# A change to a kernel

A Trainium2 kernel in raw Bass. Each change is traced through the code before it is run; then its result is given, and at the end why.

## The inputs

From the reference program:

~~~python
kernel_name = 'mk_gnn_preln_d1_gnn_r32_5bd920'
_drawn_inputs = setup_inputs
def setup_inputs(seed: int=0):
    np.random.seed(seed)
    _w = jnp.asarray
    def _rec_inputs():
        import jax
        import jax.numpy as jnp
        _gk = jax.random.key(seed)
        x = -0.0005121 + 1.001 * jax.random.normal(jax.random.fold_in(_gk, 1), (3125, 64), jnp.float32)
        _s = jax.random.randint(jax.random.fold_in(_gk, 2), (25000,), 0, 3125, jnp.int32)
        _d = jax.random.randint(jax.random.fold_in(_gk, 3), (25000,), 0, 3125, jnp.int32)
        _loop = jnp.arange(3125, dtype=jnp.int32)
        src = jnp.concatenate([_s, _d, _loop])
        dst = jnp.concatenate([_d, _s, _loop])
        _o = jnp.argsort(dst, stable=True)
        src = src[_o]
        dst = dst[_o]
        edge_attr_3 = 0.000669165 + 0.999965 * jax.random.normal(jax.random.fold_in(_gk, 11), (53125, 3), jnp.float32)
        return (x, src, dst, edge_attr_3)
    x, src, dst, edge_attr_3 = _rec_inputs()
    def _L0_gnn_setup():
        import jax, jax.numpy as jnp
        import numpy as np
        N_NODES = 50000
        N_EDGES = 25000
        IN_NF = 64
        HID_NF = 64
        OUT_NF = 64
        def _linear_init(key, fan_in, fan_out):
            kw, kb = jax.random.split(key)
            bound = 1.0 / np.sqrt(fan_in)
            W = jax.random.uniform(kw, (fan_in, fan_out), jnp.float32, -bound, bound)
            b = jax.random.uniform(kb, (fan_out,), jnp.float32, -bound, bound)
            return (W, b)
        key = jax.random.key(seed)
        ks = jax.random.split(key, 9)
        h = jax.random.normal(ks[0], (N_NODES, IN_NF), jnp.float32)
        edges_index = jax.random.randint(ks[1], (2, N_EDGES), 0, N_NODES, jnp.int64)
        coord_diff = jax.random.normal(ks[2], (N_EDGES, 3), jnp.float32)
        We1, be1 = _linear_init(ks[3], 2 * IN_NF + 1, HID_NF)
        We2, be2 = _linear_init(ks[4], HID_NF, HID_NF)
        Wa, ba = _linear_init(ks[5], HID_NF, 1)
        Wn1, bn1 = _linear_init(ks[6], HID_NF + IN_NF, HID_NF)
        Wn2, bn2 = _linear_init(ks[7], HID_NF, OUT_NF)
        return {'h': h, 'edges_index': edges_index, 'coord_diff': coord_diff, 'We1': We1, 'be1': be1, 'We2': We2, 'be2': be2, 'Wa': Wa, 'ba': ba, 'Wn1': Wn1, 'bn1': bn1, 'Wn2': Wn2, 'bn2': bn2}
    _L0_gnn_all = _L0_gnn_setup()
    _L0_gnn_in = {k: v for k, v in _L0_gnn_all.items() if k in ('We1', 'be1', 'We2', 'be2', 'Wa', 'ba', 'Wn1', 'bn1', 'Wn2', 'bn2')}
    del _L0_gnn_all
    return {'x': x, 'src': src, 'dst': dst, 'edge_attr_3': edge_attr_3, 'L0_gnn_We1': _L0_gnn_in['We1'], 'L0_gnn_be1': _L0_gnn_in['be1'], 'L0_gnn_We2': _L0_gnn_in['We2'], 'L0_gnn_be2': _L0_gnn_in['be2'], 'L0_gnn_Wa': _L0_gnn_in['Wa'], 'L0_gnn_ba': _L0_gnn_in['ba'], 'L0_gnn_Wn1': _L0_gnn_in['Wn1'], 'L0_gnn_bn1': _L0_gnn_in['bn1'], 'L0_gnn_Wn2': _L0_gnn_in['Wn2'], 'L0_gnn_bn2': _L0_gnn_in['bn2']}
def setup_inputs(seed=0):
    import zlib
    import numpy as np
    out = dict(_drawn_inputs(seed))
    spreads = {}
    factors = {'edge_attr_3': 200.0,
     'L0_gnn_be1': 200.0,
     'L0_gnn_Wa': 8.0,
     'L0_gnn_bn1': 3.535,
     'L0_gnn_be2': 47.144,
     'L0_gnn_We1': 8.0}
    for name, (base, spread) in spreads.items():
        noise = np.random.default_rng([zlib.crc32(name.encode()), seed]).standard_normal(out[name].shape)
        drawn = base * np.exp(spread * noise) if base else spread * noise
        out[name] = jnp.asarray(drawn.astype(out[name].dtype))
    for name, factor in factors.items():
        out[name] = (out[name] * factor).astype(out[name].dtype)
    return out
~~~

## The kernel

This version passes the check below. Parts that the changes do not touch are left out, as marked.

~~~python
import concourse.bass as bass
from concourse import mybir
from contextlib import ExitStack
import math
def graph_layer(nc, x, src, dst, edge_attr, We1, be1, We2, be2, Wa, ba, Wn1, bn1, Wn2, bn2, out):
    f32 = mybir.dt.float32
    i32 = mybir.dt.int32
    u32 = mybir.dt.uint32
    i16 = mybir.dt.int16
    bf16 = mybir.dt.bfloat16
    ALU = mybir.AluOpType
    ACT = mybir.ActivationFunctionType
    AX = mybir.AxisListType
    NODES, F = x.shape
    EDGES = src.shape[0]
    P = 128
    TILES = 4
    CH = TILES * P
    CHUNKS = -(-EDGES // CH)
    FULL = EDGES // CH
    REST = EDGES - FULL * CH
    SLOTS = 8
    ROUNDS = CHUNKS // SLOTS
    LEAD = 6
    WIN = 112
    NP = 125
    NB = NODES // NP
    SPARE = 3136
    ROWS = SPARE + P
    ACCS = 2
    PER_ACC = TILES // ACCS
    EPS = 1e-5
    GROUP = 4
    GROUPS = [range(g, min(g + GROUP, NB)) for g in range(0, NB, GROUP)]
    PARTS = 3
    PF = PARTS * F
    DENSE = [2, 5, 7]
    DENSE_LEAD = 3
    EDGE_BASE = 3.0
    EARLY = 4
    SPLIT = 96
    assert NP * NB == NODES and ROUNDS * SLOTS == CHUNKS and CHUNKS <= P and FULL == CHUNKS - 1
    assert NODES + WIN <= ROWS and NODES < SPARE and (ROWS * F) % P == 0
    cuts = [len(DENSE) * NB * w // SLOTS for w in range(SLOTS + 1)]
    shares = [[(i, max(lo, i * NB) - i * NB, min(hi, (i + 1) * NB) - i * NB) for i in range(len(DENSE))
               if max(lo, i * NB) < min(hi, (i + 1) * NB)] for lo, hi in zip(cuts, cuts[1:])]
    SHARE = max(hi - lo for lo, hi in zip(cuts, cuts[1:]))
    shares_before = [sum(len(v) for v in shares[:w]) for w in range(SLOTS + 1)]
    assert all(hi < NB or w == DENSE[i] for w in range(SLOTS) for i, lo, hi in shares[w])
    tiles_gathered = [(s, j) for s in range(SLOTS) if s not in DENSE for j in range(TILES)]
    cuts = [-(-len(tiles_gathered) * w // SLOTS) for w in range(SLOTS + 1)]
    gathers = [tiles_gathered[lo:hi] for lo, hi in zip(cuts, cuts[1:])]
    assert all(s <= w for w in range(SLOTS) for s, j in gathers[w])
    ctx = ExitStack()
    with ctx:
        def sb(name, shape, dt=f32):
            return ctx.enter_context(nc.sbuf_tensor(name, shape, dt))
        def pb(name, shape):
            return ctx.enter_context(nc.psum_tensor(name, shape, f32))
        def sem(name):
            return ctx.enter_context(nc.semaphore(name))
        def dram(name, shape, dt=f32):
            return nc.dram_tensor(name, shape, dt, kind="Internal").ap()
        a_table = dram("a_table", [ROWS, PF], bf16)
        b_table = dram("b_table", [ROWS, PF], bf16)
        acc = [dram(f"acc{k}", [ROWS, F]) for k in range(ACCS)]
        src_rows = dram("src_rows", [CHUNKS, CH], i16)
        dst_rows = dram("dst_rows", [CHUNKS, CH], i16)
        radial_rows = dram("radial_rows", [CHUNKS, PARTS * PARTS, CH], bf16)
        w_radial_rows = dram("w_radial_rows", [PARTS, F], bf16)
        ident = sb("ident", [P, P])
        ident_bf = sb("ident_bf", [P, P], bf16)
        ones = sb("ones", [P, P])
        table_loaded = sb("table_loaded", [NP, 1])
        weight = sb("weight", [P, 1])
        limit = sb("limit", [P, 1])
        channel = sb("channel", [P, 1])
        node_of = sb("node_of", [P, NB])
        zeros = sb("zeros", [P, ROWS * F // P])
        zeros_bf = zeros.bitcast(bf16)
        we1ab = sb("we1ab", [F, 2 * F])
        we2 = sb("we2", [F + 1, F])
        wn1 = sb("wn1", [2 * F, F])
        wn2 = sb("wn2", [F, F])
        bn2_row = sb("bn2_row", [1, F])
        w_radial = sb("w_radial", [1, 2, F])
        w_radial3 = sb("w_radial3", [1, PARTS, F], bf16)
        w_radial9 = sb("w_radial9", [PARTS * PARTS, F], bf16)
        wa = sb("wa", [P, F])
        ba_col = sb("ba_col", [P, 1])
        be1_col = sb("be1_col", [F, 1])
        bn1_col = sb("bn1_col", [F, 1])
        xs = sb("xs", [NP, NB, F])
        xc = sb("xc", [NP, NB, F])
        h = sb("h", [NP, NB, F])
        stat = sb("stat", [NP, 6, NB])
        nodesT = sb("nodesT", [2 * F, NB * NP])
        hT = nodesT[0:F, :]
        a_parts = sb("a_parts", [P, NB, PARTS, F], bf16)
        b_parts = sb("b_parts", [P, NB, PARTS, F], bf16)
        ab_left = [sb(f"ab_left{g}", [NP, GROUP, 2, F]) for g in range(2)]
        arena = sb("arena", [P, 5888])
        free = [0]
        def part(columns, dt=f32):
            at = free[0]
            free[0] += columns
            v = arena[0:CHUNKS, at:at + columns]
            return v if dt is f32 else v.bitcast(dt)
        src_i = part(CH, i32)
        dst_i = part(CH, i32)
        src_f = part(CH)
        dst_f = part(CH)
        src_h = sb("src_h", [CHUNKS, CH], i16)
        dst_h = sb("dst_h", [CHUNKS, CH], i16)
        attr = part(3 * CH).rearrange("p (e k) -> p e k", k=3)
        attr2 = part(3 * CH).rearrange("p (e k) -> p e k", k=3)
        radial = part(CH)
        radial3 = sb("radial3", [CHUNKS, PARTS, CH], bf16)
        half = SHARE * CH // 2
        dense_onehot = [arena[0:NP, d * half:(d + 1) * half].bitcast(bf16).rearrange("p (b e) -> p b e", e=CH)
                        for d in range(2)]
        spread = sb("spread", [CHUNKS, 1])
        diag = sb("diag", [CHUNKS, 2, CHUNKS])
        src_cols = sb("src_cols", [P, CHUNKS, TILES])
        dst_cols = sb("dst_cols", [P, CHUNKS, TILES])
        to_spare = sb("to_spare", [P, CHUNKS, TILES])
        worst = sb("worst", [P, 1])
        fits = sb("fits", [P, 1])
        fits_i = sb("fits_i", [1, 1], i32)
        win_row = sb("win_row", [P, CHUNKS])
        src_bc = [sb(f"src_bc{s}", [P, CH], i16) for s in range(SLOTS)]
        dst_bc = [sb(f"dst_bc{s}", [WIN, CH], i16) for s in range(SLOTS)]
        window = [sb(f"window{s}", [WIN, PARTS, F], bf16) for s in range(SLOTS)]
        onehot = [sb(f"onehot{s}", [WIN, CH], bf16) for s in range(SLOTS)]
        radial9 = [sb(f"radial9_{s}", [PARTS * PARTS, CH], bf16) for s in range(SLOTS)]
        gath = [sb(f"gath{s}", [P, TILES * PF], bf16) for s in range(SLOTS)]
        dense_src = [sb(f"dense_src{i}", [NP, CH], i16) for i in range(len(DENSE))]
        gidx_a = [sb(f"gidx_a{s}", [P, TILES], u32) for s in range(SLOTS)]
        gidx_b = [sb(f"gidx_b{s}", [P, TILES], u32) for s in range(SLOTS)]
# ... lines 140 to 151 left out
        aggs = [v[0:NP, :, :, :].rearrange("p b k f -> p (b k f)").bitcast(f32)[:, 0:NB * F]
                .rearrange("p (b f) -> p b f", f=F) for v in (a_parts, b_parts)]
        sig3 = arena[0:F, 0:NB * NP]
        final = sb("final", [P, NB * NP])
        n1 = final[0:F, :]
# ... lines 157 to 162 left out
        Y_BANKS = [*zs, *zt]
# ... lines 164 to 207 left out
        a_in = [sem(f"a_in{s}") for s in range(SLOTS)]
        dense_in = [sem(f"dense_in{i}") for i in range(len(DENSE))]
        dense_made = sem("dense_made")
        dense_used = sem("dense_used")
        dense_copied = sem("dense_copied")
# ... lines 213 to 243 left out
        def after_scatters(c):
            return 16 * PER_ACC * c
        LOADED_W = 16 * 11
        def chunk_rounds(engine, step):
            for s in range(SLOTS):
                step(0, s, s, SLOTS)
            with engine.Fori(1, ROUNDS - 1) as n:
                for s in range(SLOTS):
                    step(n, s, SLOTS, SLOTS)
            for s in range(SLOTS):
                step(ROUNDS - 1, s, SLOTS, SLOTS - 1 - s)
        def ab_psum(g):
            return zt[g % 2][0:NP, 0:len(GROUPS[g]) * 2 * F].rearrange("p (b t f) -> p b t f", t=2, f=F)
        def store_tables(engine, first, end):
            engine.wait_ge(parts_made, 2 * end)
            own = slice(GROUPS[first][0], GROUPS[end - 1][-1] + 1)
            for table, parts, done in ((a_table, a_parts, a_out), (b_table, b_parts, b_out)):
                engine.dma_start(table[0:NODES, :].rearrange("(p b) f -> p b f", b=NB)[:, own, :],
                                 parts[0:NP, own, :, :].rearrange("p b k f -> p b (k f)")).then_inc(done, 16)
        def ahead(n, s, steps):
            return n + (s + steps) // SLOTS, (s + steps) % SLOTS
        def parts_until(n, w):
            return n * shares_before[SLOTS] + shares_before[w]
        def previous(n, s):
            return (n, s - 1) if s else (n - 1, SLOTS - 1)
        block = ctx.enter_context(nc.Block())
        @block.sync
        def _(sp):
# ... lines 272 to 290 left out
            sp.dma_start(src_rows[:, :], src_h[:, :]).then_inc(rows_out, 16)
            def store_radial():
                sp.wait_ge(rows_made, 3)
                v = radial_rows.rearrange("c (i j) e -> c i j e", j=PARTS)
                for j in range(PARTS):
                    sp.dma_start(v[:, :, j, :], radial3[:, :, :]).then_inc(radial_out, 16)
            def broadcast(rows, c, n):
                return rows[bass.ds(c, 1), :].to_broadcast([n, CH])
            def load_rows(c, s):
                sp.dma_start(dst_bc[s][:, :], broadcast(dst_rows, c, WIN)).then_inc(dst_in[s], 16)
                sp.dma_start(src_bc[s][:, :], broadcast(src_rows, c, P)).then_inc(src_in[s], 16)
            def load_window(c, s):
                first = sp.value_load(dst[bass.ds(c * CH, 1)].rearrange("(a b) -> a b", a=1),
                                      min_val=0, max_val=NODES - 1)
                sp.dma_start(window[s].rearrange("p k f -> p (k f)"),
                             b_table[bass.ds(first, WIN), :]).then_inc(win_in[s], 16)
                sp.dma_start(radial9[s][:, :],
                             radial_rows[bass.ds(c, 1), :, :].rearrange("a q e -> (a q) e")).then_inc(win_in[s], 16)
            def load_dense(n, i):
                sp.dma_start(dense_src[i][:, :], broadcast(src_rows, n * SLOTS + DENSE[i], NP)).then_inc(dense_in[i], 16)
            sp.wait_ge(rows_out, 32)
            for i in range(len(DENSE)):
                load_dense(0, i)
            for s in range(SLOTS):
                load_rows(s, s)
            sp.wait_ge(w_parts_made, 1)
            sp.dma_start(w_radial_rows[:, :].rearrange("k f -> (k f)").rearrange("(a q) -> a q", a=1),
                         w_radial3[:, :, :].rearrange("a k f -> a (k f)")).then_inc(w_rows_out, 16)
            sp.wait_ge(w_rows_out, 16)
            for i in range(PARTS):
                sp.dma_start(w_radial9[PARTS * i:PARTS * (i + 1), :], w_radial_rows[:, :]).then_inc(w_rows_in, 16)
            store_radial()
            store_tables(sp, 0, EARLY)
            sp.wait_ge(radial_out, 16 * PARTS)
            sp.wait_ge(table_pads, 32)
            sp.wait_ge(b_out, 32)
            for s in range(SLOTS):
                load_window(s, s)
            with sp.Fori(0, ROUNDS - 1) as n:
                for s in range(SLOTS):
                    c = n * SLOTS + s
                    if s + 2 in DENSE:
                        sp.wait_ge(dense_made, c + 3)
                        load_dense(n + 1, DENSE.index(s + 2))
                    sp.wait_ge(z1_made, c + 1)
                    sp.wait_ge(same_made, c + 1)
                    load_rows(c + SLOTS, s)
                    load_window(c + SLOTS, s)
            for k in range(ACCS):
                sp.wait_ge(scattered[k], after_scatters(CHUNKS))
                sp.dma_start(aggs[k], acc[k][0:NODES, :].rearrange("(p b) f -> p b f", b=NB)).then_inc(aggs_in, 16)
            sp.wait_ge(result_made, len(GROUPS))
            sp.dma_start(out.rearrange("(p b) f -> p b f", b=NB), result[:, :, :]).then_inc(result_out, 16)
            sp.wait_ge(result_out, 16)
        @block.gpsimd
        def _(pool):
            nc.gpsimd.memset(ones[:, :], 1.0).then_inc(ones_made, 1)
            pool.wait_ge(ones_made, 1)
            nc.gpsimd.affine_select(out=ident[:, :], in_=ones[:, :], compare_op=ALU.is_equal, fill=0.0,
                                    base=0, pattern=[[-1, P]], channel_multiplier=1).then_inc(consts, 1)
            nc.gpsimd.iota(channel[:, :], pattern=[[0, 1]], base=0, channel_multiplier=1,
                           allow_small_or_imprecise_dtypes=True).then_inc(consts, 1)
            nc.gpsimd.iota(node_of[:, :], pattern=[[1, NB]], base=0, channel_multiplier=NB,
                           allow_small_or_imprecise_dtypes=True).then_inc(consts, 1)
            pool.wait_ge(consts, 3)
            nc.gpsimd.tensor_copy(ident_bf[:, :], ident[:, :]).then_inc(consts, 1)
            pool.wait_ge(windows_known, 2)
            all_fit = pool.value_load(fits_i[0:1, 0:1], min_val=0, max_val=1)
            pool.wait_ge(table_pads, 32)
            pool.wait_ge(a_out, 32)
            def met():
                pool.sem_inc(pool_waits, 1)
            def gather(s, j):
                nc.gpsimd.indirect_dma_start(
                    out=gath[s][:, j * PF:(j + 1) * PF], out_offset=None, in_=a_table[:, :],
                    in_offset=bass.IndirectOffsetOnAxis(ap=gidx_a[s][:, j:j + 1], axis=0)).then_inc(a_in[s], 16)
            def gather_b(s):
                with pool.If(all_fit == 0):
                    pool.wait_ge(b_out, 32)
                    for j in range(TILES):
                        nc.gpsimd.indirect_dma_start(
                            out=gath_b[s][:, j * PF:(j + 1) * PF], out_offset=None, in_=b_table[:, :],
                            in_offset=bass.IndirectOffsetOnAxis(ap=gidx_b[s][:, j:j + 1], axis=0),
                        ).then_inc(b_in[s], 16)
                with pool.Else():
                    pass
            for c in range(LEAD):
# ... lines 378 to 380 left out
                gather_b(c)
            def step(n, s, before, after):
                c = n * SLOTS + s
                ns = (s + LEAD) % SLOTS
# ... lines 385 to 387 left out
                for j in range(TILES):
                    if after >= LEAD and j in (0, 2):
                        gather(*gathers[ns][j // 2])
                    if j == 0:
                        pool.wait_ge(sidx_made, c + 1)
                        pool.wait_ge(sum_copied, c + 1)
                    if before or j >= ACCS:
                        pool.wait_ge(scattered[j % ACCS], after_scatters(c) + 16 * (j // ACCS))
                    met()
# ... lines 397 to 408 left out
        def _(act):
# ... lines 410 to 432 left out
            def take_hT(g):
                blocks = GROUPS[g]
                w = len(blocks) * NP
                act.wait_ge(hT_in_psum, g + 1)
                nc.scalar.copy(hT[:, blocks[0] * NP:blocks[0] * NP + w], zs[g % 2][0:F, 0:w]).then_inc(hT_taken, 1)
            def mid(g):
                blocks = GROUPS[g]
                act.wait_ge(left_made, g + 1)
                for t, parts in enumerate((a_parts, b_parts)):
                    last = nc.scalar.copy(parts[0:NP, blocks[0]:blocks[-1] + 1, 1, :],
                                          ab_left[g % 2][:, 0:len(blocks), t, :])
                last.then_inc(mid_made, 1)
            take_hT(0)
            for g, blocks in enumerate(GROUPS):
                if g + 1 < len(GROUPS):
                    take_hT(g + 1)
                act.wait_ge(ab_in_psum, g + 1)
                v = ab_psum(g)
                for t, parts in enumerate((a_parts, b_parts)):
                    last = nc.scalar.copy(parts[0:NP, blocks[0]:blocks[-1] + 1, 0, :], v[:, :, t, :])
                last.then_inc(hi_made, 1)
                if g:
                    mid(g - 1)
                if g == 2:
                    act.wait_ge(radial_made, 1)
                    nc.scalar.copy(radial3[:, 0, :], radial).then_inc(radial_hi, 1)
                if g == 4:
                    act.wait_ge(radial_left, 1)
                    nc.scalar.copy(radial3[:, 1, :], attr2[:, :, 0]).then_inc(radial_mid, 1)
            mid(len(GROUPS) - 1)
            store_tables(act, EARLY, len(GROUPS))
            act.wait_ge(weights_in, LOADED_W)
            def dense_copy(n, i):
                act.wait_ge(dense_used, parts_until(n, DENSE[i]) + 1)
                for j in range(0, TILES, 2):
                    last = nc.scalar.copy(gath[DENSE[i]][:, j * PF:(j + 2) * PF], zt[j // 2][:, 0:2 * PF])
                last.then_inc(dense_copied, 1)
            def dense_copies(n, w):
                if w in DENSE:
                    dense_copy(n, DENSE.index(w))
            def sigmoid1(c, s):
                act.wait_ge(z1_made, c + 1)
                nc.scalar.activation(sig1[s % 2][:, :], z1[s % 2][0:F, :], ACT.Sigmoid,
                                     bias=be1_col[:, :]).then_inc(sig1_made, 1)
            sigmoid1(0, 0)
            for w in range(DENSE_LEAD):
                dense_copies(0, w)
            def copy_sums(n, s, reused):
                c = n * SLOTS + s
                act.wait_ge(sum_made, c + 1)
                if reused:
                    for k in range(ACCS):
                        act.wait_ge(scattered[k], after_scatters(c + 2 - SLOTS))
                nc.scalar.copy(summed[s].rearrange("p t f -> p (t f)"), zs[s % 2][:, 0:TILES * (F + 1)]).then_inc(sum_copied, 1)
            def step(n, s, before, after):
                c = n * SLOTS + s
                d = s % 2
                if after:
                    sigmoid1(c + 1, s + 1)
                act.wait_ge(z2_made, c + 1)
                nc.scalar.activation(sig2[d][:, :, :].rearrange("p t f -> p (t f)"), z2[d][:, 0:TILES * F],
                                     ACT.Sigmoid).then_inc(sig2_made, 1)
                if before:
                    copy_sums(*previous(n, s), before >= SLOTS)
                if after >= DENSE_LEAD:
                    dense_copies(*ahead(n, s, DENSE_LEAD))
                act.wait_ge(logit_made, c + 1)
                nc.scalar.activation(att[d][:, :], logit[d][:, :], ACT.Sigmoid,
                                     bias=ba_col[:, :]).then_inc(att_made, 1)
                act.wait_ge(att_made, c + 1)
                for j in range(TILES):
                    last = nc.scalar.mul(message[d][:, j, 0:F], e2[d][:, j, :], att[d][:, j:j + 1])
                last.then_inc(message_made, 1)
            chunk_rounds(act, step)
            copy_sums(ROUNDS - 1, SLOTS - 1, True)
            def take_aggT(g):
                o, w = GROUPS[g][0] * NP, len(GROUPS[g]) * NP
                act.wait_ge(aggT_in_psum, g + 1)
                nc.scalar.copy(nodesT[F:2 * F, o:o + w], z1[g % 2][F:2 * F, 0:w]).then_inc(aggT_taken, 1)
            take_aggT(0)
            for g, blocks in enumerate(GROUPS):
                o, w = blocks[0] * NP, len(blocks) * NP
                if g + 1 < len(GROUPS):
                    take_aggT(g + 1)
                act.wait_ge(z3_made, g + 1)
                nc.scalar.activation(sig3[:, o:o + w], z2[g % 2][0:F, 0:w], ACT.Sigmoid,
                                     bias=bn1_col[:, :]).then_inc(sig3_made, 1)
        @block.vector
        def _(dve):
            seq = [0]
            def link(ins):
                seq[0] += 1
                ins.then_inc(dve_seq, 1)
                dve.wait_ge(dve_seq, seq[0])
            nc.vector.memset(src_i[SPLIT:CHUNKS, :], NODES).then_inc(padded, 1)
            nc.vector.memset(dst_i[SPLIT:CHUNKS, :], NODES).then_inc(padded, 1)
# ... lines 529 to 550 left out
            link(nc.vector.tensor_tensor(stat[:, 5, :], stat[:, 4, :], stat[:, 3, :], ALU.mult))
            for g, blocks in enumerate(GROUPS):
                own = slice(blocks[0], blocks[-1] + 1)
                nc.vector.scalar_tensor_tensor(
                    h[:, own, :], xc[:, own, :], 0.0,
                    stat[:, 5, own].rearrange("p (b a) -> p b a", a=1).to_broadcast([NP, len(blocks), F]),
                    ALU.max, ALU.mult).then_inc(h_made, 1)
            dve.wait_ge(weight_made, 2)
            nc.vector.tensor_scalar(limit[:, :], weight[:, :], 2.0, None, ALU.mult)
# ... lines 560 to 568 left out
            link(nc.vector.tensor_scalar(radial, dst_f, (WIN - 1) / 2.0, None, ALU.subtract))
            link(nc.vector.tensor_reduce(spread[:, :], radial[:, 1:CH], axis=AX.X, op=ALU.max,
                                         apply_absolute_value=True))
            dve.wait_ge(consts, 4)
            nc.vector.tensor_scalar(diag[:, 0, :], ident[0:CHUNKS, 0:CHUNKS], dst_f[:, 0:1], None, ALU.mult)
# ... lines 574 to 581 left out
            def radial_stage(g):
                if g == 0:
                    dve.wait_ge(attr_in, 48)
                    nc.vector.tensor_tensor(attr2, attr, attr, ALU.mult).then_inc(squares_made, 1)
                if g == 1:
                    dve.wait_ge(squares_made, 1)
                    nc.vector.tensor_reduce(radial, attr2, axis=AX.X, op=ALU.add).then_inc(radial_made, 1)
                if g == 3:
                    dve.wait_ge(radial_hi, 1)
                    nc.vector.tensor_tensor(attr2[:, :, 0], radial, radial3[:, 0, :],
                                            ALU.subtract).then_inc(radial_left, 1)
                if g == 5:
                    dve.wait_ge(radial_mid, 1)
                    nc.vector.tensor_tensor(radial3[:, 2, :], attr2[:, :, 0], radial3[:, 1, :],
                                            ALU.subtract).then_inc(rows_made, 1)
            def gather_indices(c, s):
                nc.vector.tensor_copy(gidx_b[s][:, :], dst_cols[:, bass.ds(c, 1), :].rearrange("p a t -> p (a t)"))
                nc.vector.tensor_copy(gidx_a[s][:, :],
                                      src_cols[:, bass.ds(c, 1), :].rearrange("p a t -> p (a t)")).then_inc(gidx_made, 1)
            def edge_columns():
                dve.wait_ge(spread_in_psum, 1)
                link(nc.vector.tensor_reduce(worst[:, :], z1[0][:, CHUNKS:2 * CHUNKS], axis=AX.X, op=ALU.max))
                link(nc.vector.tensor_scalar(fits[:, :], worst[:, :], (WIN - 1) / 2.0, None, ALU.is_le))
                nc.vector.tensor_copy(fits_i[0:1, 0:1], fits[0:1, 0:1]).then_inc(windows_known, 1)
                link(nc.vector.tensor_scalar(win_row[:, :], z1[0][:, 0:CHUNKS], channel[:, 0:1], 1.0, ALU.add, ALU.add))
                nc.vector.tensor_scalar(win_row[:, :], win_row[:, :], fits[:, 0:1], 1.0, ALU.mult,
                                        ALU.subtract).then_inc(windows_known, 1)
                for t, cols in enumerate((src_cols, dst_cols)):
                    dve.wait_ge(cols_in_psum, t + 1)
                    link(nc.vector.tensor_copy(cols[:, :, :].rearrange("p c t -> p t c"),
                                               z2[t][:, 0:TILES * CHUNKS].rearrange("p (t c) -> p t c", t=TILES)))
                link(nc.vector.tensor_scalar(to_spare[:, :, :].rearrange("p c t -> p (c t)"),
                                             src_cols[:, :, :].rearrange("p c t -> p (c t)"),
                                             channel[:, 0:1], -1.0, ALU.subtract, ALU.mult))
                link(nc.vector.tensor_scalar(to_spare[:, :, :].rearrange("p c t -> p (c t)"),
                                             to_spare[:, :, :].rearrange("p c t -> p (c t)"),
                                             float(SPARE), None, ALU.add))
                for c in range(SLOTS):
                    gather_indices(c, c)
            def low(g):
                blocks = GROUPS[g]
                dve.wait_ge(mid_made, g + 1)
                for t, parts in enumerate((a_parts, b_parts)):
                    own = parts[0:NP, blocks[0]:blocks[-1] + 1, :, :]
                    nc.vector.tensor_tensor(own[:, :, 2, :], ab_left[g % 2][:, 0:len(blocks), t, :], own[:, :, 1, :],
                                            ALU.subtract).then_inc(parts_made, 1)
            for g, blocks in enumerate(GROUPS):
                dve.wait_ge(hi_made, g + 1)
                if g >= 2:
                    dve.wait_ge(parts_made, 2 * (g - 1))
                for t, parts in enumerate((a_parts, b_parts)):
                    last = nc.vector.tensor_tensor(ab_left[g % 2][:, 0:len(blocks), t, :], ab_psum(g)[:, :, t, :],
                                                   parts[0:NP, blocks[0]:blocks[-1] + 1, 0, :], ALU.subtract)
                last.then_inc(left_made, 1)
                if g:
                    low(g - 1)
                radial_stage(g)
                if g == 4:
                    edge_columns()
            low(len(GROUPS) - 1)
            dve.wait_ge(weights_in, LOADED_W)
            dve.wait_ge(windows_known, 2)
            def dense_one_hots(n, w):
                at = 0
                for i, lo, hi in shares[w]:
                    if lo == 0:
                        dve.wait_ge(dense_in[i], 16 * (n + 1))
                    for b in range(lo, hi):
                        last = nc.vector.tensor_scalar(dense_onehot[w % 2][:, at, :], dense_src[i][:, :],
                                                       node_of[0:NP, b:b + 1], None, ALU.is_equal)
                        at += 1
                last.then_inc(dense_made, 1)
            def one_hot(n, s):
                c = n * SLOTS + s
                dve.wait_ge(dst_in[s], 16 * (n + 1))
                nc.vector.tensor_scalar(onehot[s][:, :], dst_bc[s][:, :], win_row[0:WIN, bass.ds(c, 1)], None,
                                        ALU.is_equal).then_inc(onehot_made, 1)
            def silu1(c, s):
                dve.wait_ge(sig1_made, c + 1)
                nc.vector.scalar_tensor_tensor(e1[s % 2][0:F, :], z1[s % 2][0:F, :], be1_col[:, 0:1],
                                               sig1[s % 2][:, :], ALU.add, ALU.mult).then_inc(e1_made, 1)
            dve.wait_ge(rows_out, 32)
            dve.wait_ge(cols_in_psum, 2)
            dense_one_hots(0, 0)
            dense_one_hots(0, 1)
            for c in range(3):
                one_hot(0, c)
            for w in range(2, DENSE_LEAD + 1):
                dve.wait_ge(dense_used, parts_until(0, w - 1))
                dense_one_hots(0, w)
                if w == 2:
                    silu1(0, 0)
            def scatter_rows(n, s):
                c = n * SLOTS + s
                dve.wait_ge(sum_copied, c + 1)
                nc.vector.scalar_tensor_tensor(shift[s % 2][:, :], summed[s][:, :, F], limit[:, 0:1],
                                               to_spare[:, bass.ds(c, 1), :].rearrange("p a t -> p (a t)"),
                                               ALU.is_gt, ALU.mult).then_inc(shift_made, 1)
                dve.wait_ge(shift_made, c + 1)
                nc.vector.tensor_tensor(sidx[s][:, :], src_cols[:, bass.ds(c, 1), :].rearrange("p a t -> p (a t)"),
                                        shift[s % 2][:, :], ALU.add).then_inc(sidx_made, 1)
            def step(n, s, before, after):
                c = n * SLOTS + s
                d = s % 2
                dve.wait_ge(src_in[s], 16 * (n + 1))
                for j in range(TILES):
                    last = nc.vector.tensor_scalar(same[d][:, j, :], src_bc[s][:, j * P:(j + 1) * P],
                                                   src_cols[:, bass.ds(c, 1), j], None, ALU.is_equal)
                last.then_inc(same_made, 1)
                if after:
                    silu1(c + 1, s + 1)
                dve.wait_ge(sig2_made, c + 1)
                nc.vector.tensor_tensor(e2[d][:, :, :].rearrange("p t f -> p (t f)"), z2[d][:, 0:TILES * F],
                                        sig2[d][:, :, :].rearrange("p t f -> p (t f)"), ALU.mult).then_inc(e2_made, 1)
                dve.wait_ge(e2_made, c + 1)
                nc.vector.tensor_tensor(ewa[d][:, :, :], e2[d][:, :, :],
                                        wa[:, :].rearrange("p (t f) -> p t f", t=1).to_broadcast([P, TILES, F]),
                                        ALU.mult).then_inc(ewa_made, 1)
                if after >= 3:
                    one_hot(*ahead(n, s, 3))
                dve.wait_ge(ewa_made, c + 1)
                nc.vector.tensor_reduce(logit[d][:, :], ewa[d][:, :, :], axis=AX.X, op=ALU.add).then_inc(logit_made, 1)
                if before:
                    scatter_rows(*previous(n, s))
                if after > DENSE_LEAD:
                    dve.wait_ge(dense_used, parts_until(*ahead(n, s, DENSE_LEAD)))
                    dense_one_hots(*ahead(n, s, DENSE_LEAD + 1))
                if after >= SLOTS:
                    gather_indices(c + SLOTS, s)
            chunk_rounds(dve, step)
            scatter_rows(ROUNDS - 1, SLOTS - 1)
            dve.wait_ge(aggs_in, 16 * ACCS)
            for g, blocks in enumerate(GROUPS):
                own = slice(blocks[0], blocks[-1] + 1)
                nc.vector.tensor_tensor(aggs[0][:, own, :], aggs[0][:, own, :], aggs[1][:, own, :],
                                        ALU.add).then_inc(agg_made, 1)
            def silu3(g):
                o, w = GROUPS[g][0] * NP, len(GROUPS[g]) * NP
                dve.wait_ge(sig3_made, g + 1)
                nc.vector.scalar_tensor_tensor(n1[:, o:o + w], z2[g % 2][0:F, 0:w], bn1_col[:, 0:1],
                                               sig3[:, o:o + w], ALU.add, ALU.mult).then_inc(n1_made, 1)
            def add_x(g):
                own = slice(GROUPS[g][0], GROUPS[g][-1] + 1)
                dve.wait_ge(y_made, g + 1)
                nc.vector.tensor_tensor(result[:, own, :],
                                        Y_BANKS[g % 4][0:NP, 0:len(GROUPS[g]) * F].rearrange("p (b f) -> p b f", f=F),
                                        xs[:, own, :], ALU.add).then_inc(result_made, 1)
# ... lines 729 to 734 left out
        def _(pe):
            def edge_columns():
                pe.wait_ge(diag_made, 1)
                nc.tensor.matmul(z1[0][:, 0:2 * CHUNKS], ones[0:CHUNKS, :],
                                 diag[:, :, :].rearrange("p a c -> p (a c)"), start=True, stop=True).then_inc(spread_in_psum, 1)
                for t, rows in enumerate((src_f, dst_f)):
                    for j in range(TILES):
                        last = nc.tensor.matmul(z2[t][:, j * CHUNKS:(j + 1) * CHUNKS], rows[:, j * P:(j + 1) * P],
                                                ident[0:CHUNKS, 0:CHUNKS], start=True, stop=True)
                    last.then_inc(cols_in_psum, 1)
            pe.wait_ge(consts, 4)
            def h_transposed(g):
                pe.wait_ge(h_made, g + 1)
                if g >= 2:
                    pe.wait_ge(hT_taken, g - 1)
                for i, b in enumerate(GROUPS[g]):
                    last = nc.tensor.matmul(zs[g % 2][0:F, i * NP:(i + 1) * NP], h[:, b, :], ident[0:NP, 0:NP],
                                            start=True, stop=True)
                last.then_inc(hT_in_psum, 1)
            h_transposed(0)
            pe.wait_ge(weights_in, LOADED_W)
            for g, blocks in enumerate(GROUPS):
                if g + 1 < len(GROUPS):
                    h_transposed(g + 1)
                pe.wait_ge(hT_taken, g + 1)
                if g >= 2:
                    pe.wait_ge(left_made, g - 1)
                for i, b in enumerate(blocks):
                    last = nc.tensor.matmul(zt[g % 2][0:NP, i * 2 * F:(i + 1) * 2 * F],
                                            hT[:, b * NP:(b + 1) * NP], we1ab[:, :], start=True, stop=True)
                last.then_inc(ab_in_psum, 1)
                if g == 3:
                    edge_columns()
            pe.wait_ge(windows_known, 2)
            pe.wait_ge(parts_made, 2 * len(GROUPS))
            pe.wait_ge(w_rows_in, 16 * PARTS)
            all_fit = pe.value_load(fits_i[0:1, 0:1], min_val=0, max_val=1)
            def dense_products(n, w, part, opening=False):
                if part == len(shares[w]):
                    return
                i, lo, hi = shares[w][part]
                at = sum(end - start for _, start, end in shares[w][:part])
                if part == 0:
                    pe.wait_ge(dense_made, n * SLOTS + w + 1)
                if lo == 0 and (i or not opening):
                    pe.wait_ge(dense_copied, n * len(DENSE) + i)
                if lo == 0:
                    for bank in zt:
                        nc.tensor.matmul(bank[:, 0:2 * PF], zeros_bf[0:1, 0:P], zeros_bf[0:1, 0:2 * PF],
                                         start=True, stop=False)
                for b in range(lo, hi):
                    for j in range(TILES):
                        last = nc.tensor.matmul(zt[j // 2][:, j % 2 * PF:(j % 2 + 1) * PF],
                                                dense_onehot[w % 2][:, at + b - lo, j * P:(j + 1) * P],
                                                a_parts[0:NP, b, :, :].rearrange("p k f -> p (k f)"),
                                                start=False, stop=(b == NB - 1 and j % 2 == 1))
                last.then_inc(dense_used, 1)
            def picked(s, source, j, k):
                at = (j * PARTS + k) * F
                return nc.tensor.matmul(z1[s % 2][0:F, j * P:(j + 1) * P], source[:, at:at + F], ident_bf[:, :],
                                        start=False, stop=(source is gath[s] and j == TILES - 1 and k == PARTS - 1))
            def first_layer(n, s):
                c = n * SLOTS + s
                d = s % 2
                pe.wait_ge(onehot_made, c + 1)
                pe.wait_ge(win_in[s], 32 * (n + 1))
                for k in range(PARTS):
                    nc.tensor.matmul(z1[d][0:F, :], window[s][:, k, :], onehot[s][:, :], start=(k == 0), stop=False)
                nc.tensor.matmul(z1[d][0:F, :], w_radial9[:, :], radial9[s][:, :], start=False, stop=False)
                with pe.If(all_fit == 0):
                    pe.wait_ge(b_in[s], 16 * TILES * (n + 1))
                    for j in range(TILES):
                        for k in range(PARTS):
                            picked(s, gath_b[s], j, k)
                with pe.Else():
                    pass
                if s in DENSE:
                    pe.wait_ge(dense_copied, n * len(DENSE) + DENSE.index(s) + 1)
                else:
                    pe.wait_ge(a_in[s], 16 * TILES * (n + 1))
                for j in range(TILES):
                    for k in range(PARTS):
                        last = picked(s, gath[s], j, k)
                last.then_inc(z1_made, 1)
            for w in range(DENSE_LEAD):
                for part in range(2):
                    dense_products(0, w, part, opening=True)
                if w:
                    first_layer(0, w - 1)
            def sum_by_src(n, s):
                c = n * SLOTS + s
                d = s % 2
                pe.wait_ge(same_made, c + 1)
                pe.wait_ge(message_made, c + 1)
                for j in range(TILES):
                    last = nc.tensor.matmul(zs[d][:, j * (F + 1):(j + 1) * (F + 1)], same[d][:, j, :],
                                            message[d][:, j, :], start=True, stop=True)
                last.then_inc(sum_made, 1)
            def step(n, s, before, after):
                c = n * SLOTS + s
                d = s % 2
                pe.wait_ge(e1_made, c + 1)
                for j in range(TILES):
                    last = nc.tensor.matmul(z2[d][:, j * F:(j + 1) * F], e1[d][:, j * P:(j + 1) * P], we2[:, :],
                                            start=True, stop=True)
                last.then_inc(z2_made, 1)
                if before:
                    sum_by_src(*previous(n, s))
                if after >= DENSE_LEAD:
                    dense_products(*ahead(n, s, DENSE_LEAD), 0)
                if after >= 2:
                    first_layer(*ahead(n, s, 2))
                if after >= DENSE_LEAD:
                    dense_products(*ahead(n, s, DENSE_LEAD), 1)
            chunk_rounds(pe, step)
            sum_by_src(ROUNDS - 1, SLOTS - 1)
            def agg_transposed(g):
                pe.wait_ge(agg_made, g + 1)
                if g >= 2:
                    pe.wait_ge(aggT_taken, g - 1)
                for i, b in enumerate(GROUPS[g]):
                    last = nc.tensor.matmul(z1[g % 2][F:2 * F, i * NP:(i + 1) * NP], aggs[0][:, b, :],
                                            ident[0:NP, 0:NP], start=True, stop=True)
                last.then_inc(aggT_in_psum, 1)
            def second_product(g):
                pe.wait_ge(n1_made, g + 1)
                if g >= 4:
                    pe.wait_ge(result_made, g - 3)
                for i, b in enumerate(GROUPS[g]):
                    y = Y_BANKS[g % 4][0:NP, i * F:(i + 1) * F]
                    nc.tensor.matmul(y, ones[0:1, 0:NP], bn2_row[:, :], start=True, stop=False)
                    last = nc.tensor.matmul(y, n1[:, b * NP:(b + 1) * NP], wn2[:, :], start=False, stop=True)
                last.then_inc(y_made, 1)
            agg_transposed(0)
            for g, blocks in enumerate(GROUPS):
                o, w = blocks[0] * NP, len(blocks) * NP
                if g + 1 < len(GROUPS):
                    agg_transposed(g + 1)
                pe.wait_ge(aggT_taken, g + 1)
                if g >= 2:
                    pe.wait_ge(n1_made, g - 1)
                nc.tensor.matmul(z2[g % 2][0:F, 0:w], wn1[:, :], nodesT[:, o:o + w], start=True,
                                 stop=True).then_inc(z3_made, 1)
                if g:
                    second_product(g - 1)
            second_product(len(GROUPS) - 1)
_INS = ['x', 'src', 'dst', 'edge_attr_3', 'L0_gnn_We1', 'L0_gnn_be1', 'L0_gnn_We2', 'L0_gnn_be2', 'L0_gnn_Wa',
        'L0_gnn_ba', 'L0_gnn_Wn1', 'L0_gnn_bn1', 'L0_gnn_Wn2', 'L0_gnn_bn2']
def kernel(**inputs):
# ... lines 884 to 889 left out
    for name in _INS:
        a = _np.ascontiguousarray(inputs[name])
        arrays[f"in_{name}_dram"] = a
        args.append(nc.dram_tensor(f"in_{name}_dram", a.shape, _mybir.dt.from_np(a.dtype), kind="ExternalInput").ap())
    args.append(nc.dram_tensor("out_dram", inputs['x'].shape, _mybir.dt.float32, kind="ExternalOutput").ap())
# ... lines 895 to 898 left out
~~~

## The check

Each version is built for the chip and then run in the instruction-level simulator with its race detector on. The run must end, and the outputs must be finite and agree with the reference within bounds. A version can fail by a data race, a semaphore race, a deadlock, NaN or inf, wrong values, a read of memory that it has not written, or a refusal by the build. The simulator fills memory that was never written with NaN and refuses most reads of bytes that still belong to an earlier tile.

## Change 1, to the kernel above

~~~diff
--- before.py
+++ after.py
@@ -34,7 +34,7 @@
     GROUPS = [range(g, min(g + GROUP, NB)) for g in range(0, NB, GROUP)]
     PARTS = 3
     PF = PARTS * F
-    DENSE = [2, 5, 7]
+    DENSE = [1, 3, 5, 7]
     DENSE_LEAD = 3
     EDGE_BASE = 3.0
     EARLY = 4
@@ -99,7 +99,7 @@
         a_parts = sb("a_parts", [P, NB, PARTS, F], bf16)
         b_parts = sb("b_parts", [P, NB, PARTS, F], bf16)
         ab_left = [sb(f"ab_left{g}", [NP, GROUP, 2, F]) for g in range(2)]
-        arena = sb("arena", [P, 5888])
+        arena = sb("arena", [P, 6656])
         free = [0]
         def part(columns, dt=f32):
             at = free[0]
~~~

### Trace

1. Hunks.
 - `DENSE = [2, 5, 7]` becomes `[1, 3, 5, 7]`. This alters `shares`, `SHARE`, `shares_before`, `gathers`, the count of `dense_src` and `dense_in`, the dense slots of `gath`, and the counts on `dense_made`, `dense_used` and `dense_copied`.
 - `arena` grows from 5888 to 6656 fp32 columns, which carries `dense_onehot`.

2. Constants: NB = 25, CHUNKS = 104, ROUNDS = 13, SLOTS = 8. The cuts of 4·25 = 100 blocks are 0, 12, 25, 37, 50, 62, 75, 87, 100. So shares[0] = (0,0,12), shares[1] = (0,12,25), shares[2] = (1,0,12), and so on to shares[7] = (3,12,25): one part for each w, `shares_before` = 0..8, SHARE = 13. The assert `hi < NB or w == DENSE[i]` holds at w = 1, 3, 5, 7.

3. Is the arena large enough? `half` = 13·512/2 = 3328, and two of them make 6656, exactly the new width. `sig3` needs 3125 columns. The views fit.

4. Does SBUF still hold it? Growth is 3072 B for `arena` and 1024 B for a fourth `dense_src`, 4096 B in all. The printed tensors come to roughly 169 KB per partition; `gath_b`, `e1`, `message`, `summed` and others are in lines left out, so the total cannot be formed. The space question stays open as a small risk.

5. Do the gathers still index legally? Gathered slots are 0, 2, 4, 6, giving 16 tiles, two per w: gathers[0] = (0,0),(0,1); gathers[1] = (0,2),(0,3); gathers[7] = (6,2),(6,3). The assert `s <= w` holds, and `gathers[ns][j // 2]` uses indices 0 and 1 only. Each gathered slot gets four tiles, matching `a_in[s], 16 * TILES * (n + 1)`. Lines 385 to 387 (step, partly left out) hold the rest of the waits.

6. Does the opening order close? TensorE runs products w = 0, products w = 1, `first_layer(0, 0)`, then products w = 2, whose lo is 0 and i is 1, so it waits `dense_copied` ≥ 1. ScalarE passes `sigmoid1(0, 0)` on z1_made = 1, then `dense_copy(0, 0)` waits `dense_used` ≥ parts_until(0,1)+1 = 2, which products w = 1 already gave. `first_layer(0, 1)` waits `dense_copied` ≥ 1. VectorE builds w = 2 after `dense_used` ≥ 1 and w = 3 after ≥ 2. This closes. `dense_products(..., 1)` returns at `part == len(shares[w])`.

7. Is every `dense_src` refilled each round? The reader waits `dve.wait_ge(dense_in[i], 16 * (n + 1))` when lo == 0. The opening `load_dense(0, i)` gives each `dense_in[i]` 16. Refills come only from the sync loop: `if s + 2 in DENSE:` with `load_dense(n + 1, DENSE.index(s + 2))`, s in 0..7.
 - s = 1 gives 3, index 1; s = 3 gives 5, index 2; s = 5 gives 7, index 3.
 - s = 0, 2, 4 and 6 give 2, 4, 6 and 8, none in DENSE; s = 7 gives 9.
 - Index 0 (DENSE[0] = 1) would need s = −1, which never occurs.
 In the old list every entry was at least 2 (s = 0, 3, 5), so all were refilled. Now `dense_in[0]` stays at 16 for the whole run.

8. Who meets that first? VectorE in round 0, s = 4: after = 8 > 3, so `dense_one_hots(*ahead(0, 4, 4))` is `dense_one_hots(1, 0)`. shares[0] = (0, 0, 12), lo == 0, so it waits `dense_in[0]` ≥ 32. No printed instruction except `load_dense` increments this semaphore, and no later pass supplies it.

9. What follows? VectorE stops inside step 4, so `dense_made` never reaches 9. TensorE at round 0, s = 5 calls `dense_products(1, 0, 0)` and waits `dense_made` ≥ 9. VectorE also never makes `same` or `e2` for chunk 5, so sync stops on `same_made`. A middle round would stop the same way, and the last is never reached. No other engine can release `dense_in[0]`.

10. Could something else fail earlier? The wait `dense_in[0]` ≥ 16 in round 0 is met by one increment of 16 from its own load, so no stale value is read before the stop. The `dense_copied` and `dense_used` counts close through the opening. Only a space refusal at the build (step 4) could come before the hang.

11. Ranking: the missing refill of `dense_src[0]` is certain on every schedule, and VectorE waits for 32 on a semaphore that ends at 16. A refusal for space is only possible. The forecast is a deadlock in round 0, at VectorE's preparation for round 1.

Verdict before the run: it deadlocks (chance of passing: 2 in 100).

### Result

The version deadlocked.

~~~text
DeadlockException: Deadlock detected!
simulate(): machine quiescent with 29 timeline(s) still parked — deadlock:
  core 0 I-1977: parked on SemWait { wait: SyncWait { sync_type: semaphore, id: 198, ant_name: Some("logit_made"), wait_mode: sem_ge_imm, wait_value: Some(6), wait_reg: None }, receive_overhead_ns: 8 }
  core 0 I-2761: parked on SemWait { wait: SyncWait { sync_type: semaphore, id: 173, ant_name: Some("dense_in0"), wait_mode: sem_ge_imm, wait_value: Some(32), wait_reg: None }, receive_overhead_ns: 7 }
[cut]
~~~

## Trying a fix

Steps 7 and 8 found this fault. I-2761 is VectorE's round 1 wait, `dense_in0` at 32 against the single opening 16; I-1977 is ScalarE in chunk 5, awaiting `logit_made` 6. The message is cut. The repair must refill `dense_src[0]` each round, after `dense_made` reaches `8n + 2`.

~~~diff
--- before.py
+++ after.py
@@ -330,7 +330,8 @@
                 for s in range(SLOTS):
                     c = n * SLOTS + s
-                    if s + 2 in DENSE:
-                        sp.wait_ge(dense_made, c + 3)
-                        load_dense(n + 1, DENSE.index(s + 2))
+                    for i, w in enumerate(DENSE):
+                        if s == max(w - 2, 0):
+                            sp.wait_ge(dense_made, n * SLOTS + w + 1)
+                            load_dense(n + 1, i)
                     sp.wait_ge(z1_made, c + 1)
                     sp.wait_ge(same_made, c + 1)
~~~

Slot 0 now refills index 0 after `dense_made` reaches `8n + 2`, which VectorE gives before needing round n + 1 at s = 4. That wait also orders the refill after the last read. The other three loads keep their places and counts. The run reached simulation, so space is settled. Left are the left-out gather waits and the wider `dense_onehot`, which now covers `radial` and any left-out arena view; the printed waits cover `radial`. Chance of passing: 88 in 100.

The patched version passed the check.

The run confirms that all rounds complete with the four-slot list, under the race detector. It was not run on a chip. The patch cures the fault: it adds the missing load at s = 0 behind its own wait, leaves the trips and counts of the other three loads as they were, and keeps the list and the `arena` width. The printed code shows no other place to mend. The forecast's doubts about left-out gather waits and arena views caused no failure, but those lines stay unseen.

## Why change 1 failed

The rule is arithmetic in the code: a wait for 32 needs a second DMA of 16, and no trip issued one for the first entry. The old list was protected because its smallest entry, 2, is the first slot that `s + 2` can reach.

A chip would stall as well: the Trainium skill's hang page lists an unsatisfiable set of semaphore waits as a cause of hangs. Not run there.

The trace in hindsight. The forecast was right. Steps 7 and 8 decided it, and both hold; the message prints the wait that they name, though not the round or the trip. Step 1 is loose on `dense_made`: it still rises once for each w, eight a round, with either list, and only sync's waits on it move. Recounted: the cuts, 2·3328 = 6656, the 4096 B of growth and `dense_made` 9 all hold. The run settles the space doubt of step 4, since the kernel was built and simulated. It also shows the opening of step 6 being passed, since `logit_made` 6 is awaited. Step 5 leaves part of the Pool step to left-out lines; the verdict does not rest on them, and the patched version passed with the same gathers.

To carry over. When a list of special slots in a modular schedule changes, enumerate the loop trips that refill each slot's buffer, and check that a guard such as `s + 2 in DENSE` reaches every entry, the smallest first, before the next round's wait on its semaphore.
